# A change to a kernel

A Trainium2 kernel in raw Bass. Each change is traced through the code before it is run; then its result is given, and at the end why.

## The inputs

The reference program's inputs, by name, type and shape:

~~~text
L0_attn_x: float32 [4, 512, 1024]
L0_attn_Wq: float32 [4096, 1024]
L0_attn_Wk: float32 [1024, 1024]
L0_attn_Wv: float32 [1024, 1024]
L0_attn_Wo: float32 [1024, 4096]
L0_attn_q_norm_w: float32 [128]
L0_attn_k_norm_w: float32 [128]
L0_ffn_lora_A: float32 [8, 16, 1024]
L0_ffn_lora_B: float32 [8, 1024, 16]
L0_ffn_W: float32 [1024, 1024]
L0_ffn_bias: float32 [1024]
L0_ffn_lora_weights: float32 [8]
~~~

## The kernel

This version passes the check below. Parts that the changes do not touch are left out, as marked.

~~~python
from contextlib import ExitStack
import concourse.bass as bass
from concourse import mybir
ALU = mybir.AluOpType
ACT = mybir.ActivationFunctionType
F32 = mybir.dt.float32
F32R = mybir.dt.float32r
P = 128
BATCH, S, D = 4, 512, 1024
H, HKV, HD = 32, 8, 128
G = H // HKV
NT = S // P
NK = D // P
TILE = 1024
# ... lines 15 to 18 left out
KV, Q01, Q23 = 0, 1, 2
PROJ = [[(Q23, t) for t in range(4)],
        [(KV, 0), (KV, 1), (KV, 2)],
        [(KV, 3), (Q01, 0), (Q01, 1)],
        [(Q01, 2), (Q01, 3)]]
P_AT = [P * i * (i + 1) // 2 for i in range(NT)]
PT_AT = [sum(S - P * m for m in range(k)) for k in range(NT)]
SLOT2 = 2
SLOT3 = 3
# ... lines 28 to 33 stand in the diff
        self.n = b * HKV + g
# ... lines 35 to 41 stand in the diff
    def gate(self, c):
# ... lines 43 to 49 stand in the diff
            return ctx.enter_context(nc.sbuf_tensor(name, shape, dt))
        def ps(name):
            return ctx.enter_context(nc.psum_tensor(name, [P, 512], F32))
        def sem(name):
            return ctx.enter_context(nc.semaphore(name))
        weff = nc.dram_tensor("weff", [NK, P, TILE], F32).ap()
        gate_dram = nc.dram_tensor("gate_dram", [NK, P, S], F32).ap()
        xtok = sb("xtok", [P, NT, D])
        xn_hi, xn_lo = sb("xn_hi", [P, NK, S], F32R), sb("xn_lo", [P, NK, S], F32R)
        acc = sb("acc", [P, NK, S])
        stage_a, stage_b = sb("stage_a", [P, 2, TILE]), sb("stage_b", [P, 2, TILE])
        wa_hi, wa_lo = sb("wa_hi", [P, 2, 2 * TILE], F32R), sb("wa_lo", [P, 2, 2 * TILE], F32R)
        wb_hi, wb_lo = sb("wb_hi", [P, 2, TILE], F32R), sb("wb_lo", [P, 2, TILE], F32R)
# ... lines 63 to 66 left out
        prob = sb("prob", [P, PW])
        pT_hi, pT_lo = sb("pT_hi", [P, PW], F32R), sb("pT_lo", [P, PW], F32R)
        bias_sb = sb("bias_sb", [P, 2, S])
        o_hi, o_lo = sb("o_hi", [P, 2, 2, S], F32R), sb("o_lo", [P, 2, 2, S], F32R)
        g_buf, x_buf = sb("g_buf", [P, 2, S]), sb("x_buf", [P, 2, S])
# ... lines 72 to 78 stand in the diff
        var_x, rinv_x, tmp_x, lnv_x = (sb(n, [P, NT]) for n in ("var_x", "rinv_x", "tmp_x", "lnv_x"))
        negmax, rowsum, rs_inv = (sb(n, [P, NT]) for n in ("negmax", "rowsum", "rs_inv"))
        bn = sb("bn", [P, NT, 12])
        mv = sb("mv", [P, NT, 2])
        proj_ps = [ps("proj0"), ps("proj1")]
        sc_ps = [ps("sc0"), ps("sc1")]
        tr_ps = [ps("tr0"), ps("tr1"), ps("tr2")]
        ot_ps = ps("ot")
        const_in = sem("const_in")
# ... lines 88 to 96 stand in the diff
        a_done = sem("a_done")
        out_done = sem("out_done")
        gate_done = sem("gate_done")
        s_done = sem("s_done")
        tr_done = sem("tr_done")
        pv_done = sem("pv_done")
        weff_done = sem("weff_done")
        a_free = sem("a_free")
        wa_hi_done, wb_hi_done = sem("wa_hi_done"), sem("wb_hi_done")
        exp_done = sem("exp_done")
        tr_hi = sem("tr_hi")
        ot_hi = sem("ot_hi")
        v_hi_done = sem("v_hi_done")
        ln_done, r0_done = sem("ln_done"), sem("r0_done")
# ... lines 111 to 116 stand in the diff
        fin_step, fin_done = sem("fin_step"), sem("fin_done")
        scored = sem("scored")
        rs_ready = sem("rs_ready")
        prob_ready = sem("prob_ready")
        tr_free = sem("tr_free")
# ... lines 122 to 124 left out
        var_ready = sem("var_ready")
        newton = sem("newton")
# ... lines 127 to 133 stand in the diff
        ln_stat, ln_newton, ln_ready = sem("ln_stat"), sem("ln_newton"), sem("ln_ready")
# ... lines 135 to 141 stand in the diff
            gate_at.append(buf[:, 0:S])
            x_at.append(buf[:, S:2 * S])
        gate_at.append(x_buf[:, 1, :])
        x_at.append(g_buf[:, 0, :])
        def wait_alone(eng, semaphore, value):
            eng.wait_ge(semaphore, value)
            eng.nop().then_inc(passed, 1)
        block = ctx.enter_context(nc.Block())
        @block.sync
        def _(sp):
            sp.nop().then_inc(gate_out[0], 16)
# ... lines 153 to 167 stand in the diff
                    sp.dma_start(stage_a[:, half, :], wa[dram * 2 + half]).then_inc(a_in[half], 16)
            def load_b(src, slot, free):
                sp.wait_ge(wb_ready, free)
                sp.dma_start(stage_b[:, slot, :], src).then_inc(b_in[slot], 16)
            def store_gate(b8, c):
# ... lines 173 to 202 stand in the diff
                sp.dma_start(x_at[c], xT[bass.ds(b8 + c, 1)].rearrange("o p n -> (o p) n")
                             ).then_inc(fin_in[c], 16)
# ... lines 205 to 216 stand in the diff
                             ).then_inc(x_in, 16)
                load_b(weff[3], 1, b40 + 4)
                load_b(weff[4], 0, b40 + 5)
                load_a(pos, 3, 3)
                store_gate(b8, 0)
                load_b(weff[5], 1, b40 + 6)
                store_gate(b8, 1)
                load_b(wo[0], 0, b40 + 7)
                load_a(pos, 4, 4)
                store_gate(b8, 2)
# ... lines 227 to 232 left out
                with sp.Fori(0, 3) as pair:
                    for h in range(2):
                        g = sp.snap(pair * 2 + (1 + h))
                        p, f = Pos(sp, b, g), sp.snap(b * 40 + g * 4)
                        load_b(wo[g * 4 - 1], 1, f + 6)
                        load_a(p, 3, g * 3 + 3)
                        load_b(wo[g * 4], 0, f + 7)
                        load_a(p, 4, g * 3 + 4)
                        load_b(wo[g * 4 + 1], 1, f + 8)
# ... lines 242 to 248 stand in the diff
                load_a(p, 4, 1)
                load_b(weff[7], 1, b40 + 36)
                load_b(wo[28], 0, b40 + 37)
                load_b(wo[29], 1, b40 + 38)
                load_result(stored, b8, 0, (v_ready, p.at(1, 1)))
# ... lines 254 to 257 left out
                load_result(stored, b8, 2, (tr_done, p.tb(10) + 1))
                load_result(stored, b8, 3, (tr_done, p.tb(22) + 1))
                for c in range(4, NK):
                    load_result(stored, b8, c)
                for c in range(NK):
# ... lines 263 to 272 stand in the diff
            pe.nop().then_inc(gate_done, GATE_LEAD)
            pe.nop().then_inc(pv_done, 1)
            before = [None, None]
            turn = [0]
            def proj_bank(release):
                n = turn[0] % 2
                if before[n] is not None:
                    pe.wait_ge(*before[n])
                before[n] = release
                turn[0] += 1
                return proj_ps[n]
            def three(out, hi_l, lo_l, hi_r, lo_r, first, last):
                pe.matmul(out, hi_l, hi_r, start=first, stop=False)
                pe.matmul(out, hi_l, lo_r, start=False, stop=False)
                return pe.matmul(out, lo_l, hi_r, start=False, stop=last)
            def project(pos, tile, t):
                slot = tile_slot(pos, tile)
                bank = proj_bank((a_free, pos.at(12, 4 * tile + t + 1 + 1)))
                if t == 0:
                    pe.wait_ge(wa_ready, pos.at(6, 2 * tile + 2 + SLOT2))
                for k in range(NK):
                    cols = slice(t * P, t * P + P)
                    w = slice(k * 256, k * 256 + 256)
                    mm = three(bank[:, 0:256], xn_hi[:, k, cols], xn_lo[:, k, cols],
                               wa_hi[:, slot, w], wa_lo[:, slot, w], k == 0, k == NK - 1)
                mm.then_inc(a_done, 1)
            def gate(pos, c, slot, pieces):
                bank = proj_bank((gate_free, pos.gate(c + 1)))
                pe.wait_ge(wb_ready, pieces)
                for k in range(NK):
                    w = slice(k * P, k * P + P)
                    mm = three(bank[:], wb_hi[:, slot, w], wb_lo[:, slot, w],
                               xn_hi[:, k, :], xn_lo[:, k, :], k == 0, k == NK - 1)
                mm.then_inc(gate_done, 1)
            def out_proj(pos, j, pair, slot, chunks):
                for c in chunks:
                    bank = proj_bank((out_free, pos.out(j, c + 1 + SLOT2)))
                    for hh in range(2):
                        w = slice(hh * 512 + c * P, hh * 512 + c * P + P)
                        mm = three(bank[:], wb_hi[:, slot, w], wb_lo[:, slot, w],
                                   o_hi[:, pair, hh, :], o_lo[:, pair, hh, :], hh == 0, hh == 1)
                    mm.then_inc(out_done, 1)
# ... lines 315 to 321 left out
            def attend(k):
                w = slice(PT_AT[k], PT_AT[k] + S - P * k)
                mm = three(ot_ps[:, P * k:S], v_hi[:, k, :], v_lo[:, k, :],
                           pT_hi[:, w], pT_lo[:, w], k == 0, k == NT - 1)
                if k == NT - 1:
                    mm.then_inc(pv_done, 1)
            def attend_ready(pos, j, before_bank):
                pe.wait_ge(tr_free, pos.tb(before_bank) + (1 + SLOT3))
                pe.wait_ge(ot_free, pos.at(4, j + 1))
            def turn_bank(pos, c):
                pe.wait_ge(tr_free, pos.tb(c) + (2 if c < 0 else 1))
                return tr_ps[(c + 1) % 3]
            def turn_probs(pos, c, key_tiles):
                for n, k in enumerate(key_tiles):
                    bank = turn_bank(pos, c + n)
                    for i in range(k, NT):
                        a = P_AT[i] + k * P
                        mm = pe.transpose(bank[:, i * P:i * P + P], prob[:, a:a + P], ident_sb[:])
                    mm.then_inc(tr_done, 1)
            def turn_rows(pos, rows, col, c, tile):
                pe.wait_ge(rows_ready, pos.at(3, tile + 1))
                bank = turn_bank(pos, c)
                for t in range(NT):
                    mm = pe.transpose(bank[:, t * P:t * P + P], rows[:, t, col:col + P], ident_sb[:])
                mm.then_inc(tr_done, 1)
# ... lines 347 to 349 left out
            def turn_x(pos, c0, chunks):
                for c in chunks:
                    bank = turn_bank(pos, c0 + c)
                    for t in range(NT):
                        mm = pe.transpose(bank[:, t * P:t * P + P], xtok[:, t, c * P:c * P + P],
# ... lines 355 to 379 stand in the diff
                pos.parity = gp
                for j in range(G):
                    pe.wait_ge(tr_free, pos.tb(5 * j - 5 if j else -1 if first else -2) + (1 + SLOT3))
# ... lines 383 to 395 left out
                    if behind:
                        pe.wait_ge(tr_free, pos.tb(5 * j - 1) + (1 + SLOT3))
# ... lines 398 to 418 left out
                    if last and j == 3:
                        turn_x(pos, 15, (2, 3, 4))
                        pe.wait_ge(wb_ready, pieces + SLOT2)
# ... lines 422 to 429 left out
                    if not late_gate:
                        pe.wait_ge(wb_ready, pieces + SLOT2)
# ... lines 432 to 444 left out
                    if last and j == 2:
                        pe.wait_ge(ln_ready, pos.b * 4 + 8)
# ... lines 447 to 453 stand in the diff
                before[0], before[1] = (out_free, pos.out(2, -1 + SLOT2)), (out_free, pos.out(2, SLOT2))
                pe.wait_ge(tr_free, pos.tb(-3) + (1 + SLOT3))
# ... lines 456 to 461 stand in the diff
                gate(pos, 1, 1, pos.at(0, 2 + SLOT2, 40))
                body(pos, 0, True, False)
                with pe.Fori(0, 3) as pair:
                    for h in range(2):
                        p = Pos(pe, b, pair * 2 + (1 + h))
# ... lines 467 to 474 left out
                for k in range(NT):
                    if k == NT - 1:
                        pe.wait_ge(tr_free, p.tb(26) + (1 + SLOT3))
                    attend(k)
                out_proj(p, 3, 0, 1, (3,))
                for j in range(2):
                    pe.wait_ge(wb_ready, p.at(4, 11 + j + SLOT2, 8))
# ... lines 482 to 491 stand in the diff
                for half in range(2):
                    act.wait_ge(a_in[half], pos.at(48, 16 * (tile + 1)))
                    if half == 0 and used is not None:
                        act.wait_ge(*used)
                    act.activation(wa_hi[:, slot, half * TILE:(half + 1) * TILE], stage_a[:, half, :],
                                   ACT.Copy).then_inc(wa_hi_done, 1)
            def out_used(pos, j):
                return out_done, pos.out(j, 4 + OUT_LEAD)
            def gate_used(pos, c):
                return gate_done, pos.gate(c + 1 + GATE_LEAD)
            def split_b(slot, landed, used):
                act.wait_ge(b_in[slot], landed)
                act.wait_ge(*used)
                act.activation(wb_hi[:, slot, :], stage_b[:, slot, :], ACT.Copy).then_inc(wb_hi_done, 1)
            def copy_rows(pos, tile, t):
                act.wait_ge(a_done, pos.at(12, 4 * tile + t + 1))
# ... lines 508 to 514 left out
            def take_hi(pos, c, dst, src=None, scale=1.0):
                act.wait_ge(tr_done, pos.tb(c) + 1)
                bank = tr_ps[(c + 1) % 3][:]
                act.activation(dst, bank if src is None else bank[:, src], ACT.Copy, scale=scale
                               ).then_inc(tr_hi, 1)
            def exps(pos, j):
                for i in range(NT):
                    act.wait_ge(scored, pos.at(16, 4 * j + i + 1 + SLOT2))
# ... lines 523 to 525 left out
            def head_out(pos, j, pair, hh):
                act.wait_ge(pv_done, pos.at(4, j + 1 + 1))
                act.activation(o_hi[:, pair, hh, :], ot_ps[:], ACT.Copy).then_inc(ot_hi, 1)
            def gate_exp_of(pos, c):
                bank = turn[0] % 2
# ... lines 531 to 537 left out
                act.activation(x_buf[:, c % 2, :], proj_ps[bank][:], ACT.Identity,
                               bias=fb[:, c:c + 1]).then_inc(gate_free, 1)
# ... lines 540 to 542 left out
            turn = [0]
            act.wait_ge(ln_var, 1)
# ... lines 545 to 564 stand in the diff
                    if not (first and j == 0):
                        head_out(pos, j - 1, 0 if j in (1, 2) else 1, (j - 1) % 2)
# ... lines 567 to 622 left out
                    if last and j == 2:
                        for c in range(2):
                            take_hi(pos, 15 + c, xn_hi[:, c, :])
                    if first and j < 2:
                        gate_exp_of(pos, 3 + 2 * j)
                    if first and j == 1:
                        act.wait_ge(ln_var, pos.b + 2)
# ... lines 630 to 652 stand in the diff
                split_b(0, pos.at(0, 32, 320), gate_used(pos, 0))
                gate_exp_of(pos, 1)
                body(pos, 0, True, False)
                with act.Fori(0, 3) as pair:
                    for h in range(2):
                        turn[0] = 0
                        body(Pos(act, b, pair * 2 + (1 + h)), (1 + h) % 2, False, False)
                turn[0] = 0
                p = Pos(act, b, 7)
# ... lines 662 to 673 stand in the diff
                    w = slice(half * TILE, (half + 1) * TILE)
                    pool.wait_ge(wa_hi_done, pos.at(6, 2 * tile + half + 1))
                    pool.tensor_tensor(wa_lo[:, slot, w], stage_a[:, half, :], wa_hi[:, slot, w],
                                       ALU.subtract).then_inc(wa_ready, 1)
            def low_b(slot, made):
                pool.wait_ge(wb_hi_done, made)
                pool.tensor_tensor(wb_lo[:, slot, :], stage_b[:, slot, :], wb_hi[:, slot, :],
                                   ALU.subtract).then_inc(wb_ready, 1)
            def bias_of(pos, j):
# ... lines 683 to 696 stand in the diff
                        wait_alone(pool, bias_ready, pos.at(4, 4))
                        if last:
                            pool.tensor_copy(slope[:], slope0[:]).then_inc(slope_ready, 1)
                        else:
                            pool.tensor_scalar(slope[:], slope[:], 0.5, None, ALU.mult
# ... lines 702 to 712 left out
                    if last and j in (1, 2):
                        low_b(1, pos.at(4, [8, 10][j - 1], 8))
                    if j == 0:
                        low_a(pos, 3 + KV, gp)
                    if j == 1:
# ... lines 718 to 728 stand in the diff
                    for h in range(2):
                        body(Pos(pool, b, pair * 2 + (1 + h)), (1 + h) % 2, False, False)
                p = Pos(pool, b, 7)
                body(p, 1, False, True)
                low_b(1, p.at(4, 12, 8))
                for c in range(NK):
# ... lines 735 to 749 stand in the diff
                dve.tensor_tensor(tmp[:, 0:n], tmp[:, 0:n], var[:, 0:n], ALU.mult).then_inc(done, 1)
                dve.wait_ge(done, count(2))
                dve.tensor_scalar(tmp[:, 0:n], tmp[:, 0:n], -0.5, 1.5, ALU.mult, ALU.add
                                  ).then_inc(done, 1)
                dve.wait_ge(done, count(3))
# ... lines 755 to 763 stand in the diff
                    return
                ins.then_inc(ln_stat, 1)
                wait_alone(dve, ln_stat, r(2, 1))
                for t in range(NT):
                    ins = dve.bn_aggr(mv[:, t, :], bn[:, t, :])
                ins.then_inc(ln_stat, 1)
                dve.wait_ge(ln_stat, r(2, 2))
                dve.tensor_scalar(var_x[:], mv[:, :, 1], LN_EPS, None, ALU.add).then_inc(ln_var, 1)
            def scale_x(r, tiles):
                if 0 in tiles:
                    dve.wait_ge(ln_r0, r(1, 1))
                    newton_step(NT, lambda c: r(4, c), ln_newton, rinv_x, var_x, tmp_x)
                for t in tiles:
                    dve.tensor_scalar(xtok[:, t, :], xtok[:, t, :], mv[:, t, 0:1], rinv_x[:, t:t + 1],
                                      ALU.subtract, ALU.mult).then_inc(ln_ready, 1)
# ... lines 779 to 796 left out
            def scale_rows(pos, tile):
# ... lines 798 to 806 left out
                dve.tensor_tensor(r, r, f, ALU.mult).then_inc(rows_ready, 1)
            def take_lo(pos, c, dst, hi, src=None, scale=None):
                dve.wait_ge(tr_hi, pos.tb(c) + 1)
                bank = tr_ps[(c + 1) % 3][:]
                bank = bank if src is None else bank[:, src]
                if scale is None:
                    dve.tensor_tensor(dst, bank, hi, ALU.subtract).then_inc(tr_free, 1)
                else:
                    dve.scalar_tensor_tensor(out=dst, in0=bank, scalar=scale, in1=hi, op0=ALU.mult,
                                             op1=ALU.subtract).then_inc(tr_free, 1)
            def bias_and_max(pos, j, c=None):
                if c is not None:
                    gate_sum(pos, c)
                dve.wait_ge(bias_ready, pos.at(4, j + 1))
                for i in range(NT):
# ... lines 822 to 825 left out
                    dve.tensor_tensor_reduce(prob[:, P_AT[i]:P_AT[i] + w], sc_ps[i % 2][:, 0:w],
                                             bias_sb[:, j % 2, S - w:S], -1.0, 3e38,
                                             ALU.add, ALU.min, negmax[:, i:i + 1]).then_inc(scored, 1)
# ... lines 829 to 840 left out
            def add_out(pos, j, c, chunk, copy):
                bank = proj_ps[turn[0] % 2][:]
# ... lines 843 to 845 left out
                if copy:
                    dve.tensor_copy(a, bank).then_inc(out_free, 1)
                else:
                    dve.tensor_tensor(a, a, bank, ALU.add).then_inc(out_free, 1)
            def gate_sum(pos, c):
                e = g_buf[:, c % 2, :]
                dve.wait_ge(gate_exp, pos.gate(c + 1))
                dve.tensor_scalar(e, e, 1.0, None, ALU.add).then_inc(gate_step, 1)
# ... lines 854 to 860 left out
            def gate_product(pos, c):
                z = x_buf[:, c % 2, :]
                dve.wait_ge(gate_step, pos.at(0, 2 * c + 2, 16))
                dve.tensor_tensor(z, z, g_buf[:, c % 2, :], ALU.mult).then_inc(gate_ready, 1)
# ... lines 865 to 871 left out
            GATE_PARTS = [[None, (2, (0,)), (2, (1, 2)), (2, (3,))],
                          [None, None, None],
# ... lines 874 to 886 stand in the diff
                dve.wait_ge(lora_hi, i + 1)
# ... lines 888 to 899 stand in the diff
                    bias_and_max(pos, j, 7 if last and j == 3 else None)
                    if last and j == 3:
# ... lines 902 to 928 left out
                    for tile, t in groups:
                        row_stats(pos, tile, t)
                        turn[0] += 1
                        at = groups.index((tile, t))
# ... lines 933 to 939 stand in the diff
                            if (tile, t) != groups[-1]:
                                scale_rows(pos, tile)
# ... lines 942 to 947 left out
                    half = 4 * (j % 2)
# ... lines 949 to 983 left out
                    if last and j == 2:
                        for c in range(2):
                            take_lo(pos, 15 + c, xn_lo[:, c, :], xn_hi[:, c, :])
                    if adds:
# ... lines 988 to 994 stand in the diff
                    for t in range(NT):
                        row_stats(pos, tile, t)
# ... lines 997 to 1002 stand in the diff
                gate(pos, 0, (0, 1))
                body(pos, 0, True, False)
                with dve.Fori(0, 3) as pair:
# ... lines 1006 to 1013 left out
                for c in range(NK + 1):
                    if c < NK:
                        add_out(p, 4, c, c, False)
                    if c > 0:
                        done = c - 1
                        dve.wait_ge(out_free, p.out(4, done + 1 + SLOT2))
                        loads = 16 if done == NK - 1 else 32
# ... lines 1021 to 1026 stand in the diff
    from concourse.bass_utils import run_bass_kernel_spmd
    def f(name):
        return np.asarray(inputs[name])
    x = f("L0_attn_x")
    x_tok = x.reshape(BATCH, NT, P, D).transpose(0, 2, 1, 3)
# ... lines 1032 to 1035 left out
    wa = np.concatenate([wkv, wq], axis=4).transpose(3, 4, 0, 2, 1, 5).reshape(HKV * 6, P, TILE)
    wo = f("L0_attn_Wo").T.reshape(HKV, 2, 2, HD, 2, 512).transpose(0, 1, 4, 3, 2, 5)
    key = np.arange(S)[None, :] - np.arange(P)[:, None] - (S - P)
# ... lines 1039 to 1045 stand in the diff
        "wT": f("L0_ffn_W").T.reshape(NK, P, D),
        "lora_a": f("L0_ffn_lora_A").reshape(P, D),
        "lora_bt": f("L0_ffn_lora_B").transpose(0, 2, 1).reshape(P, D),
        "lw": f("L0_ffn_lora_weights").reshape(8, 1),
# ... lines 1050 to 1053 left out
        "slopes": np.tile(np.array([start * start ** i for i in range(G)], np.float32), (P, 1)),
# ... lines 1055 to 1063 left out
~~~

## The check

Each version is built for the chip and then run in the instruction-level simulator with its race detector on. The run must end, and the outputs must be finite and agree with the reference within bounds. A version can fail by a data race, a semaphore race, a deadlock, NaN or inf, wrong values, a read of memory that it has not written, or a refusal by the build. The simulator fills memory that was never written with NaN and refuses most reads of bytes that still belong to an earlier tile. The race detector takes semaphore waits and drains, with what follows from them, as order. Queue order serves between TensorE's matmuls and transposes, except in the row-tile case below; on another engine it does not order a compute instruction's write after an earlier compute instruction's read, whatever the distance. It also counts as data races, when nothing orders them, two engines on one PSUM bank and 32-partition quadrant, reads included; two matmuls from different row tiles of one tiling mode into one bank and quadrant; and two Pool instructions in which different Q7 cores both read or both write the same 16 partitions, the cores being counted from each operand's start partition. A wait on an engine's compute instruction covers its earlier compute instructions. Most reads of SBUF or PSUM bytes last written under another tensor's name are refused, padding included.

## Change 1, to the kernel above

~~~diff
--- before.py
+++ after.py
@@ -28,6 +28,8 @@
 OUT_LEAD = 8
 GATE_LEAD = 2
 FIN_LEAD = NK
+def held(eng, v):
+    return v if isinstance(v, int) else eng.snap(v)
 class Pos:
     def __init__(self, eng, b, g):
         self.eng, self.b, self.kept = eng, b, {}
@@ -35,7 +37,7 @@
     def at(self, k, c, kb=0):
         if (k, kb) not in self.kept:
             v = self.n * k + self.b * kb if kb else self.n * k
-            self.kept[k, kb] = self.eng.snap(v)
+            self.kept[k, kb] = held(self.eng, v)
         return self.kept[k, kb] + c
     def out(self, j, c):
         return self.at(16, 4 * j - 8 + c)
@@ -43,7 +45,7 @@
         return self.at(0, c, 8)
     def tb(self, c):
         return self.at(21, c + 10, 8)
-def build_layer(nc, x_tok, x_last, xT, wa, wo, wT, lora_a, lora_bt, lw, ffn_b, qw, kw, rel, slopes,
+def build_layer(nc, x_tok, x_first, xT, wa, wo, wT, lora_a, lora_bt, lw, ffn_b, qw, kw, rel, slopes,
                 ident, outT):
     with ExitStack() as ctx:
         def sb(name, shape, dt=F32):
@@ -72,7 +74,7 @@
         ident_sb, rel_sb = sb("ident_sb", [P, P]), sb("rel_sb", [P, S])
         slope0, slope = sb("slope0", [P, G]), sb("slope", [P, G])
         qw_sb, kw_sb, qkw = sb("qw_sb", [P, 1]), sb("kw_sb", [P, 1]), sb("qkw", [P, 1])
-        fb, nfb, lw_sb = sb("fb", [P, NK]), sb("nfb", [P, NK]), sb("lw_sb", [P, 1])
+        fb, lw_sb = sb("fb", [P, NK]), sb("lw_sb", [P, 1])
         sq = sb("sq", [P, 8, HD])
         ss, var, rinv, tmp = (sb(n, [P, 8]) for n in ("ss", "var", "rinv", "tmp"))
         lnv = sb("lnv", [P, 8])
@@ -88,9 +90,10 @@
         x_in = sem("x_in")
         a_in = [sem("a_in0"), sem("a_in1")]
         b_in = [sem("b_in0"), sem("b_in1")]
-        lora_in = sem("lora_in")
-        wt_in = [sem(f"wt_in{i}") for i in range(4)]
-        weff_out = [sem(f"weff_out{i}") for i in range(4)]
+        x0_in = [sem(f"x0_in{t}") for t in range(NT)]
+        lw_in = sem("lw_in")
+        wt_in = [sem(f"wt_in{k}") for k in range(NK)]
+        weff_out = sem("weff_out")
         gate_out = [sem("gate_out0"), sem("gate_out1")]
         fin_in = [sem(f"fin_in{c}") for c in range(NK)]
         res_out = [sem("res_out0"), sem("res_out1")]
@@ -111,6 +114,7 @@
         gate_free = sem("gate_free")
         gate_exp = sem("gate_exp")
         lora_hi = sem("lora_hi")
+        merged_hi = sem("merged_hi")
         wa_ready, wb_ready = sem("wa_ready"), sem("wb_ready")
         bias_ready = sem("bias_ready")
         slope_ready = sem("slope_ready")
@@ -127,7 +131,7 @@
         rows_ready = sem("rows_ready")
         out_free = sem("out_free")
         gate_step, gate_ready = sem("gate_step"), sem("gate_ready")
-        small_ready = sem("small_ready")
+        qkw_ready = sem("qkw_ready")
         lora_ready = sem("lora_ready")
         lora_scaled = sem("lora_scaled")
         weff_ready = sem("weff_ready")
@@ -135,7 +139,16 @@
         ln_var = sem("ln_var")
         ln_log, ln_r0 = sem("ln_log"), sem("ln_r0")
         passed = sem("passed")
-        CONSTS = 8 + 7
+        CONSTS = 6
+        def gate_rows(k):
+            if k < NT:
+                return acc[:, 2 * k:2 * k + 2, :].rearrange("p a n -> p (a n)")
+            return xtok[:, k - NT, :]
+        def gate_tile(c, part):
+            if part == 1:
+                return xtok[:, :, c * P:c * P + P]
+            rows = acc[:].rearrange("p (k a) n -> p k a n", a=2)
+            return rows[:, :, c // 4, c % 4 * P:c % 4 * P + P]
         gate_at, x_at = [], []
         for buf in [raw[t][:].rearrange("p t w -> p (t w)") for t in (KV, Q01, Q23)] + [
                 xtok[:, t, :] for t in range(NT)]:
@@ -153,15 +166,21 @@
             sp.nop().then_inc(gate_out[1], 16)
             sp.nop().then_inc(res_out[0], 16)
             sp.nop().then_inc(res_out[1], 16)
-            sp.dma_start(xtok[:], x_last).then_inc(x_in, 16)
-            for dst, src in ((ident_sb, ident), (rel_sb, rel), (slope0, slopes), (qw_sb, qw),
-                             (kw_sb, kw), (fb, ffn_b), (slope, slopes)):
+            sp.dma_start(xtok[:, 0, :], x_first[:, 0, :]).then_inc(x0_in[0], 16)
+            sp.dma_start(ident_sb[:], ident).then_inc(const_in, 16)
+            for t in range(1, NT):
+                sp.dma_start(xtok[:, t, :], x_first[:, t, :]).then_inc(x0_in[t], 16)
+            for half in range(2):
+                sp.dma_start(stage_a[:, half, :], wa[half]).then_inc(a_in[half], 16)
+            for dst, src in ((rel_sb, rel), (slope0, slopes), (slope, slopes), (qw_sb, qw),
+                             (kw_sb, kw)):
                 sp.dma_start(dst[:], src).then_inc(const_in, 16)
+            sp.dma_start(stage_b[:, 0, :], lora_a).then_inc(b_in[0], 16)
+            sp.dma_start(stage_b[:, 1, :], lora_bt).then_inc(b_in[1], 16)
+            sp.dma_start(fb[:], ffn_b).then_inc(lw_in, 16)
             for n in range(8):
                 sp.dma_start(lw_sb[16 * n:16 * n + 16, :],
-                             lw[n:n + 1, :].to_broadcast([16, 1])).then_inc(const_in, 16)
-            sp.dma_start(stage_b[:, 0, :], lora_a).then_inc(lora_in, 16)
-            sp.dma_start(stage_b[:, 1, :], lora_bt).then_inc(lora_in, 16)
+                             lw[n:n + 1, :].to_broadcast([16, 1])).then_inc(lw_in, 16)
             def load_a(pos, tile, dram):
                 for half in range(2):
                     sp.wait_ge(wa_ready, pos.at(6, 2 * tile + half + 1))
@@ -173,30 +192,19 @@
                 sp.wait_ge(gate_ready, b8 + (c + 1))
                 sp.dma_start(gate_dram[c], x_buf[:, c % 2, :]).then_inc(gate_out[c % 2], 16)
             for half in range(2):
-                sp.dma_start(stage_a[:, half, :], wa[half]).then_inc(a_in[half], 16)
+                sp.wait_ge(wa_ready, SLOT2 + half + 1)
+                sp.dma_start(stage_a[:, half, :], wa[2 + half]).then_inc(a_in[half], 16)
             for k in range(NK):
-                if k >= 4:
-                    sp.wait_ge(weff_out[k - 4], 16)
-                sp.dma_start(acc[:, 2 * (k % 4):2 * (k % 4) + 2, :].rearrange("p a n -> p (a n)"),
-                             wT[k]).then_inc(wt_in[k % 4], 16)
-                if k == 3:
-                    for half in range(2):
-                        sp.wait_ge(wa_ready, SLOT2 + half + 1)
-                        sp.dma_start(stage_a[:, half, :], wa[2 + half]).then_inc(a_in[half], 16)
-                if k >= 3:
-                    for m in ([0] if k == 3 else [k - 3]):
-                        sp.wait_ge(weff_ready, 2 * m + 2)
-                        sp.dma_start(weff.rearrange("c d (k o) -> d c k o", k=NK)[:, :, m, :],
-                                     acc[:, 2 * (m % 4):2 * (m % 4) + 2, :].rearrange(
-                                         "p a (c o) -> p (a c) o", o=P)).then_inc(weff_out[m % 4], 16)
-            for m in range(NK - 3, NK):
-                sp.wait_ge(weff_ready, 2 * m + 2)
-                sp.dma_start(weff.rearrange("c d (k o) -> d c k o", k=NK)[:, :, m, :],
-                             acc[:, 2 * (m % 4):2 * (m % 4) + 2, :].rearrange(
-                                 "p a (c o) -> p (a c) o", o=P)).then_inc(weff_out[m % 4], 16)
-            sp.wait_ge(lora_ready, 4)
-            for i in range(4):
-                sp.wait_ge(weff_out[i], 32)
+                if k == NT:
+                    sp.wait_ge(tr_done, NK)
+                sp.dma_start(gate_rows(k), wT[k]).then_inc(wt_in[k], 16)
+            load_a(Pos(sp, 0, 0), Q23, 2)
+            for k in range(NK):
+                sp.wait_ge(weff_ready, 2 * k + 2)
+                sp.dma_start(weff.rearrange("c d (k o) -> d c k o", k=NK)[:, :, k, :],
+                             gate_rows(k).rearrange("p (c o) -> p c o", o=P)
+                             ).then_inc(weff_out, 16)
+            sp.wait_ge(weff_out, 16 * NK)
             def load_result(stored, b8, c, after=None):
                 if after is not None:
                     sp.wait_ge(*after)
@@ -205,12 +213,13 @@
                 if c < NK - 1:
                     sp.wait_ge(gate_out[c % 2], stored[c % 2] + (16 * (c // 2) + 32))
                     sp.dma_start(gate_at[c], gate_dram[c]).then_inc(fin_in[c], 16)
-            with sp.Fori(0, BATCH) as b:
+            def batch(b, opening):
                 pos = Pos(sp, b, 0)
-                b8, b40 = sp.snap(b * 8), sp.snap(b * 40)
-                load_b(weff[0], 0, b40 + 1)
-                load_a(pos, Q23, 2)
-                load_b(weff[1], 1, b40 + 2)
+                b8, b40 = held(sp, b * 8), held(sp, b * 40)
+                if not opening:
+                    load_b(weff[0], 0, b40 + 1)
+                    load_a(pos, Q23, 2)
+                    load_b(weff[1], 1, b40 + 2)
                 load_b(weff[2], 0, b40 + 3)
                 sp.wait_ge(tr_done, pos.tb(-2))
                 sp.dma_start(xtok[:], x_tok[bass.ds(b, 1)].rearrange("o p t d -> (o p) t d")
@@ -242,7 +251,7 @@
                         load_b(wo[g * 4 + 2], 0, f + 9)
                         load_a(p, 5, g * 3 + 5)
                 p = Pos(sp, b, 7)
-                stored = [sp.snap(b * 64), sp.snap(b * 48)]
+                stored = [held(sp, b * 64), held(sp, b * 48)]
                 load_b(weff[6], 1, b40 + 34)
                 load_a(p, 3, 0)
                 load_b(wo[27], 0, b40 + 35)
@@ -263,10 +272,13 @@
                     sp.wait_ge(fin_done, b8 + (c + 1 + FIN_LEAD))
                     sp.dma_start(outT[bass.ds(b8 + c, 1)].rearrange("o p n -> (o p) n"),
                                  acc[:, c, :]).then_inc(res_out[c % 2], 16)
+            batch(0, True)
+            with sp.Fori(1, BATCH) as b:
+                batch(b, False)
             for i in range(2):
                 sp.wait_ge(res_out[i], 64 * BATCH + 16)
                 sp.wait_ge(gate_out[i], [64, 48][i] * BATCH + 16)
-            sp.wait_ge(x_in, 16 * (BATCH + 1))
+            sp.wait_ge(x_in, 16 * BATCH)
         @block.tensor
         def _(pe):
             pe.nop().then_inc(out_done, OUT_LEAD)
@@ -355,25 +367,26 @@
                                           ident_sb[:])
                     mm.then_inc(tr_done, 1)
             pe.wait_ge(const_in, 16 * CONSTS)
-            pe.wait_ge(ln_ready, 4)
-            for c in range(NK):
+            for c in range(2 * NT):
+                t, half = divmod(c, 2)
+                pe.wait_ge(ln_ready, t + 1)
                 pe.wait_ge(tr_free, c + 1)
-                for t in range(NT):
-                    mm = pe.transpose(tr_ps[c % 3][:, t * P:t * P + P], xtok[:, t, c * P:c * P + P],
+                for i in range(4):
+                    k = 4 * half + i
+                    mm = pe.transpose(tr_ps[c % 3][:, i * P:i * P + P], xtok[:, t, k * P:k * P + P],
                                       ident_sb[:])
                 mm.then_inc(tr_done, 1)
-            pe.wait_ge(lora_ready, 4)
-            for n in range(2 * NK):
-                if n >= 2:
-                    pe.wait_ge(weff_ready, n - 1)
-                k, half = divmod(n, 2)
-                a, o = slice(k * P, k * P + P), slice(half * 512, half * 512 + 512)
-                three(proj_ps[n % 2][:], o_hi[:, 0].rearrange("p h s -> p (h s)")[:, a],
-                      o_lo[:, 0].rearrange("p h s -> p (h s)")[:, a],
-                      o_hi[:, 1].rearrange("p h s -> p (h s)")[:, o],
-                      o_lo[:, 1].rearrange("p h s -> p (h s)")[:, o], True, True
-                      ).then_inc(weff_done, 1)
-            pe.wait_ge(weff_ready, 2 * NK)
+            def merge_gate():
+                pe.wait_ge(lora_ready, 4)
+                for n in range(2 * NK):
+                    bank = proj_bank((weff_ready, n + 1))
+                    k, half = divmod(n, 2)
+                    a, o = slice(k * P, k * P + P), slice(half * 512, half * 512 + 512)
+                    three(bank[:], o_hi[:, 0].rearrange("p h s -> p (h s)")[:, a],
+                          o_lo[:, 0].rearrange("p h s -> p (h s)")[:, a],
+                          o_hi[:, 1].rearrange("p h s -> p (h s)")[:, o],
+                          o_lo[:, 1].rearrange("p h s -> p (h s)")[:, o], True, True
+                          ).then_inc(weff_done, 1)
             def tile_slot(pos, tile):
                 return (pos.parity + tile) % 2
             def body(pos, gp, first, last):
@@ -447,7 +460,7 @@
                         turn_x(pos, 15, (0, 1))
                     if not late_gate:
                         out_proj(pos, j, pair, slot, (3,))
-            with pe.Fori(0, BATCH) as b:
+            def batch(b, opening):
                 turn[0] = 0
                 pos = Pos(pe, b, 0)
                 pos.parity = 0
@@ -456,6 +469,8 @@
                 for tile in (KV, Q01):
                     for t in range(NT):
                         project(pos, tile, t)
+                if opening:
+                    merge_gate()
                 gate(pos, 0, 0, pos.at(0, 1 + SLOT2, 40))
                 turn_rows(pos, raw[KV], 0, -2, KV)
                 turn_queries(pos, 0, -1)
@@ -482,10 +497,12 @@
                     if j == 0:
                         pe.wait_ge(ot_free, p.at(4, 4 + 1))
                     out_proj(p, 4 + j, 1, j, range(4))
+            batch(0, True)
+            with pe.Fori(1, BATCH) as b:
+                batch(b, False)
         @block.scalar
         def _(act):
             act.nop().then_inc(a_free, 1)
-            act.wait_ge(const_in, 16 * CONSTS)
             act.preload_act_table_set("natural_log_exp_and_others")
             def split_a(pos, tile, parity, used):
                 slot = (parity + tile) % 2
@@ -545,20 +562,32 @@
             act.activation(lnv_x[:], var_x[:], ACT.Ln).then_inc(ln_log, 1)
             act.wait_ge(ln_log, 1)
             act.activation(rinv_x[:], lnv_x[:], ACT.Exp, scale=-0.5).then_inc(ln_r0, 1)
-            for tile in (KV, Q01):
-                for half in range(2):
-                    act.wait_ge(a_in[half], 16 * (tile + 1))
-                    act.activation(wa_hi[:, tile, half * TILE:(half + 1) * TILE],
-                                   stage_a[:, half, :], ACT.Copy).then_inc(wa_hi_done, 1)
-            for c in range(NK):
+            def first_a(tile, half):
+                act.wait_ge(a_in[half], 16 * (tile + 1))
+                act.activation(wa_hi[:, tile, half * TILE:(half + 1) * TILE],
+                               stage_a[:, half, :], ACT.Copy).then_inc(wa_hi_done, 1)
+            for c in range(2 * NT):
+                if c in (0, 2):
+                    first_a(KV, c // 2)
+                t, half = divmod(c, 2)
                 act.wait_ge(tr_done, c + 1)
-                act.activation(xn_hi[:, c, :], tr_ps[c % 3][:], ACT.Copy).then_inc(tr_hi, 1)
-            act.wait_ge(lora_in, 32)
+                act.activation(xn_hi[:, 4 * half:4 * half + 4, t * P:t * P + P],
+                               tr_ps[c % 3][:].rearrange("p (k o) -> p k o", o=P), ACT.Copy
+                               ).then_inc(tr_hi, 1)
+            act.wait_ge(b_in[0], 16)
             act.activation(o_hi[:, 0].rearrange("p h s -> p (h s)"), stage_b[:, 0, :], ACT.Copy
                            ).then_inc(lora_hi, 1)
             act.wait_ge(lora_scaled, 1)
             act.activation(o_hi[:, 1].rearrange("p h s -> p (h s)"), stage_b[:, 1, :], ACT.Copy
                            ).then_inc(lora_hi, 1)
+            first_a(Q01, 0)
+            def split_merged():
+                for part in range(2):
+                    act.wait_ge(weff_ready, 8 * part + 7)
+                    for c in range(2):
+                        act.activation(wb_hi[:, c, part * 512:part * 512 + 512].rearrange(
+                            "p (k o) -> p k o", o=P), gate_tile(c, part), ACT.Copy
+                            ).then_inc([merged_hi, wb_hi_done][part], 1)
             def body(pos, gp, first, last):
                 for j in range(G):
                     exps(pos, j)
@@ -630,23 +659,31 @@
                         act.activation(lnv_x[:], var_x[:], ACT.Ln).then_inc(ln_log, 1)
                         act.wait_ge(ln_log, pos.b + 2)
                         act.activation(rinv_x[:], lnv_x[:], ACT.Exp, scale=-0.5).then_inc(ln_r0, 1)
-            act.wait_ge(small_ready, 2)
-            with act.Fori(0, BATCH) as b:
+            act.wait_ge(qkw_ready, 1)
+            act.wait_ge(lw_in, 16 * 9)
+            def batch(b, opening):
                 turn[0] = 0
                 pos = Pos(act, b, 0)
                 act.wait_ge(fin_done, pos.gate(1))
                 for t in range(NT):
                     copy_rows(pos, KV, t)
                     turn[0] += 1
+                    if opening and t == 1:
+                        first_a(Q01, 1)
                 rsqrt(pos, KV, 4)
-                split_b(0, pos.at(0, 16, 320), out_used(pos, 0))
-                split_a(pos, Q23, 0, (a_done, pos.at(12, 4)))
+                if not opening:
+                    split_b(0, pos.at(0, 16, 320), out_used(pos, 0))
+                    split_a(pos, Q23, 0, (a_done, pos.at(12, 4)))
                 act.wait_ge(fin_done, pos.gate(2))
                 for t in range(NT):
                     copy_rows(pos, Q01, t)
                     turn[0] += 1
                 rsqrt(pos, Q01, 8)
-                split_b(1, pos.at(0, 16, 320), out_used(pos, 1))
+                if opening:
+                    split_a(pos, Q23, 0, (a_done, pos.at(12, 4)))
+                    split_merged()
+                else:
+                    split_b(1, pos.at(0, 16, 320), out_used(pos, 1))
                 gate_exp_of(pos, 0)
                 take_hi(pos, -2, kT_hi[:], scale=qkw[:, 0:1])
                 take_hi(pos, -1, qT_hi[:, 0, :])
@@ -662,12 +699,14 @@
                 body(p, 1, False, True)
                 head_out(p, 3, 1, 1)
                 split_b(1, p.at(32, 96, 64), out_used(p, 3))
+            batch(0, True)
+            with act.Fori(1, BATCH) as b:
+                batch(b, False)
         @block.gpsimd
         def _(pool):
             pool.nop().then_inc(wa_ready, SLOT2)
             pool.nop().then_inc(wb_ready, SLOT2)
             pool.nop().then_inc(fin_done, FIN_LEAD)
-            pool.wait_ge(const_in, 16 * CONSTS)
             def low_a(pos, tile, parity):
                 slot = (parity + tile) % 2
                 for half in range(2):
@@ -683,14 +722,26 @@
                 wait_alone(pool, scored, pos.at(16, 4 * j - 4 + SLOT2))
                 pool.tensor_scalar(bias_sb[:, j % 2, :], rel_sb[:], slope[:, j % 4:j % 4 + 1], None,
                                    ALU.mult).then_inc(bias_ready, 1)
-            pool.tensor_scalar(bias_sb[:, 0, :], rel_sb[:], slope[:, 0:1], None, ALU.mult
-                               ).then_inc(bias_ready, 1)
             for tile in (KV, Q01):
                 for half in range(2):
                     w = slice(half * TILE, (half + 1) * TILE)
                     pool.wait_ge(wa_hi_done, 2 * tile + half + 1)
                     pool.tensor_tensor(wa_lo[:, tile, w], stage_a[:, half, :], wa_hi[:, tile, w],
                                        ALU.subtract).then_inc(wa_ready, 1)
+                if tile == KV:
+                    pool.wait_ge(const_in, 16 * CONSTS)
+                    pool.tensor_scalar(bias_sb[:, 0, :], rel_sb[:], slope[:, 0:1], None, ALU.mult
+                                       ).then_inc(bias_ready, 1)
+            def low_merged():
+                for part in range(2):
+                    for c in range(2):
+                        pool.wait_ge([merged_hi, wb_hi_done][part], c + 1)
+                        w = slice(part * 512, part * 512 + 512)
+                        low = pool.tensor_tensor(
+                            wb_lo[:, c, w].rearrange("p (k o) -> p k o", o=P), gate_tile(c, part),
+                            wb_hi[:, c, w].rearrange("p (k o) -> p k o", o=P), ALU.subtract)
+                        if part == 1:
+                            low.then_inc(wb_ready, 1)
             def body(pos, gp, first, last):
                 for j in range(G):
                     if j == 3:
@@ -718,11 +769,15 @@
                         low_a(pos, 3 + Q01, gp)
                     if j == 3 and not last:
                         low_a(pos, 3 + Q23, gp)
-            with pool.Fori(0, BATCH) as b:
+            def batch(b, opening):
                 pos = Pos(pool, b, 0)
-                low_b(0, pos.at(0, 1, 40))
+                if not opening:
+                    low_b(0, pos.at(0, 1, 40))
                 low_a(pos, Q23, 0)
-                low_b(1, pos.at(0, 2, 40))
+                if opening:
+                    low_merged()
+                else:
+                    low_b(1, pos.at(0, 2, 40))
                 low_b(0, pos.at(0, 3, 40))
                 body(pos, 0, True, False)
                 with pool.Fori(0, 3) as pair:
@@ -735,15 +790,15 @@
                     pool.wait_ge(fin_step, b * 8 + (c + 1))
                     pool.tensor_tensor(acc[:, c, :], x_at[c], acc[:, c, :], ALU.add
                                        ).then_inc(fin_done, 1)
+            batch(0, True)
+            with pool.Fori(1, BATCH) as b:
+                batch(b, False)
         @block.vector
         def _(dve):
             dve.nop().then_inc(scored, SLOT2)
             dve.nop().then_inc(tr_free, SLOT3)
             dve.nop().then_inc(out_free, SLOT2)
             dve.nop().then_inc(ot_free, 1)
-            dve.wait_ge(const_in, 16 * CONSTS)
-            dve.tensor_tensor(qkw[:], qw_sb[:], kw_sb[:], ALU.mult).then_inc(small_ready, 1)
-            dve.tensor_scalar(nfb[:], fb[:], -1.0, None, ALU.mult).then_inc(small_ready, 1)
             def newton_step(n, count, done, rinv, var, tmp):
                 dve.tensor_tensor(tmp[:, 0:n], rinv[:, 0:n], rinv[:, 0:n], ALU.mult).then_inc(done, 1)
                 dve.wait_ge(done, count(1))
@@ -755,9 +810,11 @@
                 dve.tensor_tensor(rinv[:, 0:n], rinv[:, 0:n], tmp[:, 0:n], ALU.mult).then_inc(done, 1)
                 dve.wait_ge(done, count(4))
             def layer_norm_stats(loaded, r, tiles):
-                if 0 in tiles:
+                if loaded is not None and 0 in tiles:
                     dve.wait_ge(x_in, loaded)
                 for t in tiles:
+                    if loaded is None:
+                        dve.wait_ge(x0_in[t], 16)
                     for i in range(2):
                         ins = dve.bn_stats(bn[:, t, 6 * i:6 * i + 6], xtok[:, t, 512 * i:512 * i + 512])
                 if NT - 1 not in tiles:
@@ -874,13 +931,25 @@
                           [None, (4, (2,)), (4, (3,))],
                           [(5, (2,)), (5, (3,))]]
             STAT_TILES = {(1, 0): (0, 1), (1, 1): (2,), (1, 2): (3,)}
-            layer_norm_stats(16, lambda k, c: c, range(NT))
-            scale_x(lambda k, c: c, range(NT))
-            for c in range(NK):
-                dve.wait_ge(tr_hi, c + 1)
-                dve.tensor_tensor(xn_lo[:, c, :], tr_ps[c % 3][:], xn_hi[:, c, :], ALU.subtract
-                                  ).then_inc(tr_free, 1)
-            dve.wait_ge(lora_in, 32)
+            def first_lo(t):
+                for half in range(2):
+                    c = 2 * t + half
+                    dve.wait_ge(tr_hi, c + 1)
+                    x = slice(4 * half, 4 * half + 4)
+                    dve.tensor_tensor(xn_lo[:, x, t * P:t * P + P],
+                                      tr_ps[c % 3][:].rearrange("p (k o) -> p k o", o=P),
+                                      xn_hi[:, x, t * P:t * P + P], ALU.subtract
+                                      ).then_inc(tr_free, 1)
+            layer_norm_stats(None, lambda k, c: c, range(NT))
+            for t in range(NT):
+                scale_x(lambda k, c: c, (t,))
+                if t > 0:
+                    first_lo(t - 1)
+            first_lo(NT - 1)
+            dve.wait_ge(const_in, 16 * CONSTS)
+            dve.tensor_tensor(qkw[:], qw_sb[:], kw_sb[:], ALU.mult).then_inc(qkw_ready, 1)
+            dve.wait_ge(b_in[1], 16)
+            dve.wait_ge(lw_in, 16 * 9)
             dve.tensor_scalar(stage_b[:, 1, :], stage_b[:, 1, :], lw_sb[:, 0:1], LORA_SCALE,
                               ALU.mult, ALU.mult).then_inc(lora_scaled, 1)
             for i in range(2):
@@ -888,12 +957,15 @@
                 dve.tensor_tensor(o_lo[:, i].rearrange("p h s -> p (h s)"), stage_b[:, i, :],
                                   o_hi[:, i].rearrange("p h s -> p (h s)"), ALU.subtract
                                   ).then_inc(lora_ready, 2)
-            for n in range(2 * NK):
-                k, half = divmod(n, 2)
-                dve.wait_ge(wt_in[k % 4], 16 * (k // 4 + 1))
-                dve.wait_ge(weff_done, n + 1)
-                w = acc[:, 2 * (k % 4) + half, :]
-                dve.tensor_tensor(w, w, proj_ps[n % 2][:], ALU.add).then_inc(weff_ready, 1)
+            def merge_gate():
+                for n in range(2 * NK):
+                    k, half = divmod(n, 2)
+                    dve.wait_ge(wt_in[k], 16)
+                    dve.wait_ge(weff_done, n + 1)
+                    w = gate_rows(k)[:, half * 512:half * 512 + 512]
+                    dve.tensor_tensor(w, w, proj_ps[turn[0] % 2][:], ALU.add
+                                      ).then_inc(weff_ready, 1)
+                    turn[0] += 1
             turn = [0]
             def body(pos, gp, first, last):
                 for j in range(G):
@@ -933,7 +1005,7 @@
                         if first and GATE_PARTS[j][at]:
                             gate(pos, *GATE_PARTS[j][at])
                         if first and (j, at) in STAT_TILES:
-                            layer_norm_stats(pos.b * 16 + 32, lambda k, c: pos.b * k + (k + c),
+                            layer_norm_stats(pos.b * 16 + 16, lambda k, c: pos.b * k + (k + c),
                                              STAT_TILES[j, at])
                         if t == 3:
                             row_var(pos, tile)
@@ -988,7 +1060,7 @@
                         add_out(pos, j, 3, half + 3, first)
                     else:
                         turn[0] += 1
-            with dve.Fori(0, BATCH) as b:
+            def batch(b, opening):
                 turn[0] = 0
                 pos = Pos(dve, b, 0)
                 for tile in (KV, Q01):
@@ -997,6 +1069,8 @@
                         turn[0] += 1
                     row_var(pos, tile)
                     scale_rows(pos, tile)
+                if opening:
+                    merge_gate()
                 turn[0] += 2
                 take_lo(pos, -2, kT_lo[:], kT_hi[:], scale=qkw[:, 0:1])
                 take_lo(pos, -1, qT_lo[:, 0, :], qT_hi[:, 0, :])
@@ -1021,6 +1095,9 @@
                         dve.wait_ge(fin_in[done], b * loads + loads)
                         a = acc[:, done, :]
                         dve.tensor_tensor(a, a, gate_at[done], ALU.mult).then_inc(fin_step, 1)
+            batch(0, True)
+            with dve.Fori(1, BATCH) as b:
+                batch(b, False)
 def kernel(**inputs):
     import numpy as np
     import concourse.bacc as bacc
@@ -1039,7 +1116,7 @@
     start = 2.0 ** (-2.0 ** (-2.0))
     arrays = {
         "x_tok": np.roll(x_tok, -1, axis=0),
-        "x_last": x_tok[0],
+        "x_first": x_tok[0],
         "xT": x.transpose(0, 2, 1).reshape(BATCH * NK, P, S),
         "wa": wa,
         "wo": wo.reshape(HKV * 4, P, TILE),
~~~

### Trace

1. The diff, hunk by hunk.
- `held` and `Pos.at`: plain integers are no longer snapped.
- `x_last` becomes `x_first`; `nfb` goes.
- Semaphores: `lora_in` and the `weff_out` list go; `x0_in[4]`, `lw_in`, `wt_in[8]`, one `weff_out`, `merged_hi` and `qkw_ready` arrive.
- `CONSTS = 6`; `gate_rows` and `gate_tile` view `acc` and `xtok`.
- SP: prologue loads, wT into `acc` then `xtok`, weff stores; batch 0 is peeled and skips weff[0], weff[1].
- PE: prologue transposes per token tile; `merge_gate` on `proj_ps`.
- ACT: `first_a`, `split_merged` into `wb_hi`.
- Pool: `low_merged` into `wb_lo`, incrementing `wb_ready`.
- DVE: per-tile norm, `first_lo`, `merge_gate`; `x_in` base 16.
- Host: `x_first` array.

2. Constants. `const_in` gets ident, rel, slope0, slope, qw and kw, six, so 96 matches `16 * CONSTS`. `lw_in` gets fb plus eight lw pieces, nine, matching `16 * 9`. ACT reads fb after `act.wait_ge(lw_in, 16 * 9)` and qkw after `qkw_ready`. Whether left-out lines of `gate_exp_of` name `nfb` is not visible.

3. Opening norm and transposes. `x0_in[t]` at 16 covers each tile before bn_stats. The transpose for c waits `ln_ready` t+1 and `tr_free` c+1; with 3 lead, c=3 needs 4, the first `first_lo` increment, freeing bank 0. At c=7 the wait is 8, five releases, covering c=4 in bank 1. Views `[P,4,128]` agree on both sides. Does DVE stall? `scale_x` of t=1 precedes `first_lo(0)`, which needs only `ln_ready` 1. It closes.

4. wa in the opening. `first_a(KV, 0)` and `(KV, 1)` run before c=0 and c=2; Pool takes `wa_ready` from 2 to 4. SP waits 3 and 4, then loads wa[2], wa[3]. `first_a(Q01, 0)` gives 5; `first_a(Q01, 1)` comes after two KV `copy_rows`, giving 6. PE's KV projection needs 4, its Q01 projection 6. `load_a(Q23)` waits 5 and 6, and the a_in target is 48, the third load. No cycle: KV projection needs neither that load nor wT.

5. wT landing. k=0..3 go to untouched `acc`. k=4 waits `tr_done` 8, and every transpose follows `ln_ready`, which covers DVE's xtok accesses. `wt_in[k]` is 16 for each. DVE `merge_gate` waits it and `weff_done` n+1. Closed.

6. Merge banks. PE has turned 8 projections, then 16 merges: turn 24, so gate 0 uses bank 0. DVE also counts 8 and 16, then adds 2. ACT's turn is 8, also bank 0. `proj_bank((weff_ready, n + 1))` makes n=2 wait 1 and gate 0 wait 15, the last user of bank 0. Parity holds.

7. weff stores. Each k waits `weff_ready` 2k+2; SP then waits `weff_out` 128 in full. A full total is sound here, since the eight DMAs together cannot reach it early.

8. `split_merged`. Part 0 waits 7: half 0 of k=0..3 is n=0,2,4,6, all within seven. Part 1 waits 15: n=8,10,12,14. Columns are c*128 of each row block, for c=0,1, which match weff[0], weff[1]. `wb_hi` has no earlier reader. Closed.

9. stage_b counts. lora takes the first 16 of `b_in[0]` and `b_in[1]`; weff[2] makes 32, matching the later `pos.at(0, 32, 320)`. Does the weff[2] load overwrite stage_b slot 0 under DVE's o_lo read? That read precedes `lora_ready`, then PE, then `weff_ready`, which SP waited. Ordered.

10. `acc` afterwards. Does the first `add_out` copy overrun part 0 reads? Pool's part 0 instructions precede its `wb_ready` increment to 3, and PE waits 3 before gate 0, hence before any out_proj. A wait on a compute instruction covers its engine's earlier compute ones, so this holds.

11. `xtok` afterwards. In batch 0 SP runs `load_b(weff[2], 0, b40 + 3)`, which waits `wb_ready` 3, then `sp.wait_ge(tr_done, pos.tb(-2))`, then `sp.dma_start(xtok[:], x_tok[...])`. Is every merged-gate reader of `xtok` finished by then?
- Pool order in `low_merged`: part 0 c=0, part 0 c=1, part 1 c=0, part 1 c=1. Only part 1 increments. `wb_ready` starts at SLOT2 = 2, becomes 3 after part 1 c=0 and 4 after part 1 c=1.
- `pos.tb(-2)` for batch 0 is 0 + (-2 + 10) = 8. The prologue alone brings `tr_done` to 8, so this wait holds already.
- Part 1 c=1 reads `gate_tile(1, 1)`, that is `xtok[:, :, 128:256]`, after the increment to 3. The DMA writes all of `xtok`.

12. Could another wait close it? The next load, `load_b(weff[3], 1, b40 + 4)`, waits 4, but it stands after the xtok DMA in SP's stream. `weff_out` 128 follows DVE's merge and the store reads, not the splits. The load of weff[2] itself is not waited by SP. `load_a(Q23)` waits 5 and 6 concern `stage_a`. None covers Pool's c=1.

13. The ACT side. `split_merged` part 1 c=1 reads the same columns and raises `wb_hi_done` to 2. Pool's part 1 c=0 waits only `wb_hi_done` 1, so `wb_ready` 3 does not imply that ACT read either. Before the change, nothing read `xtok` after the prologue transposes, so `tr_done` 8 was enough; now two later readers exist. Part 1 c=0 is covered on both engines: its hi copy by `wb_hi_done` 1 and its low by `wb_ready` 3.

14. Later batches. `load_b(weff[0])` and `weff[1]` run, weff comes from DRAM, and `xtok` has no merged readers; `x_in` reaches 64, as the final wait asks. Nothing further there.

15. Weighing. The xtok DMA against Pool's (and ACT's) part 1 c=1 read has no ordering edge on any schedule, so a race detector should report it at the opening batch. Wrong or mixed gate weights could also result, but the race is met first. No deadlock was found on the printed lines; the unseen `nfb` use does not carry the verdict. The forecast is a data race on `xtok`.

Verdict before the run: it fails with a data race (chance of passing: 5 in 100).

### Result

The version failed with a data race.

~~~text
RaceCondition: Single-core race (core 0)
WRITE(xtok) without proper synchronization with prior op READ(xtok) which is Pool instruction #16, but this WRITE is only synchronized with Pool instructions through #15. The current op is SDMA packets on HWDGE queue of SP (qSPDynamicHW) engines 0,1,2,3,4,5,6,7,8,9,10,11,12,13,14,15 (#44 on engine 0).
Prior Instruction I-10150 :  PL TensorTensor wait:S[wb_hi_done]>=2 out=[dt.float32r@wb_lo_set+1536:[[2048, 128], [1, 512]]] in=[dt.float32@xtok_set+128:[[4096, 128], [1024, 4], [1, 128]], dt.float32r@wb_hi_set+1536:[[2048, 128], [1, 512]]] op=AluOpType.subtract  update:S[wb_ready]++1
Current Instruction I-116 :  SP DMACopy wait:S[tr_done]>=8 out=[dt.float32@xtok_set:[[4096, 128], [1, 4096]]] in=[dt.float32@x_tok_set:[[4096, 128], [1, 4096]]] queue=qSPDynamicHW mode=Copy oob_is_err=True cce_op=AluOpType.bypass single_packet=False ant_dge_precooked=True  update:S[x_in]+=16
~~~

## Trying a fix

Step 11 found it: I-116, the `xtok` load, waits only `tr_done` 8, while Pool's I-10150 is the second part 1 read, `wb_hi_done` 2, raising `wb_ready` to 4. SP must wait for that 4, which also covers step 13's ACT read.

~~~diff
--- before.py
+++ after.py
@@ -223,4 +223,6 @@
                 load_b(weff[2], 0, b40 + 3)
                 sp.wait_ge(tr_done, pos.tb(-2))
+                if opening:
+                    sp.wait_ge(wb_ready, 2 + SLOT2)
                 sp.dma_start(xtok[:], x_tok[bass.ds(b, 1)].rearrange("o p t d -> (o p) t d")
                              ).then_inc(x_in, 16)
~~~

`wb_ready` 4 is Pool's last merged subtract, which itself waited `wb_hi_done` 2, so every split read of `xtok` precedes the load. Nothing behind the new wait is needed to reach it: wT, `load_a(Q23)` and the weff stores are already issued, and `load_b(weff[3])` waits the same 4. The count in later batches stays untouched. What remains is a fault later in the run that the first race hid, perhaps in left-out lines. Chance of passing: 83 in 100.

The patched version passed the check.

The pass confirms that waiting for the last merged subtract cures the reported race, and no second fault showed in the simulator; the patched version was not run on a chip. The pass covers ACT's read too, through `wb_hi_done` 2. All that goes is the unsafe start of batch 0's `xtok` load before that subtract; the opening merge and the later batches keep their order. The printed lines show no other place to mend.

## Why change 1 failed

The deciding rule, in the Trainium skill's architecture overview, is that engines run independently and order only through semaphores. SP's place in its own queue therefore says nothing of Pool's progress beyond the count waited for. The same SP lines stood in the earlier passing kernel, whose weff merge used `acc` alone, so no opening reader of `xtok` followed its transposes. A chip could overwrite `xtok` before Pool reads it; how often is not run.

The trace in hindsight. The forecast was right, by the true cause. Steps 11 and 12 decided it, and both hold.

Step 13 adds that ACT's c=1 copy is equally unordered with the DMA; the code supports this, though the message names only the Pool read. Its count of two later readers leaves out DVE's merge and the weff stores, which also read `xtok` after the transposes; SP's wait for `weff_out` 128 covers those.

The patched version's pass settles the open point of step 2 about `nfb` in left-out lines, and agrees with the closings of steps 3 to 10.

To carry over. When a change gives a buffer new readers, check that the waits before its next overwrite cover the last of them on each engine, directly or through another engine's wait: count which increment each reader, or a later instruction that covers it, makes and which value the writer's queue has waited for by then.
